# A change to a kernel

A Trainium2 kernel in Tile. Each change is traced through the code before it is run; then its result is given, and at the end why.

## The inputs

From the reference program:

~~~python
kernel_name = 'mk_xattn_seq_d4_seqx_r4_b4bd35'
~~~

The reference program's inputs, by name, type and shape:

~~~text
x: float32 [4, 512, 512]
ctx_2048: float32 [4, 512, 512]
mask_Bx1xSxS2_ff0: float32 [4, 1, 512, 512]
mask_BxS2_ik0: int32 [4, 512]
L0_xattn_Wq: float32 [512, 512]
L0_xattn_bq: float32 [512]
L0_xattn_Wk: float32 [512, 128]
L0_xattn_bk: float32 [128]
L0_xattn_Wv: float32 [512, 128]
L0_xattn_bv: float32 [128]
L0_xattn_Wo: float32 [512, 512]
L0_xattn_bo: float32 [512]
L0_xattn_gamma: float32 [512]
L0_xattn_beta: float32 [512]
L1_xattn_ln1_w: float32 [512]
L1_xattn_ln1_b: float32 [512]
L1_xattn_ln2_w: float32 [512]
L1_xattn_ln2_b: float32 [512]
L1_xattn_maa_x: float32 [512]
L1_xattn_maa_w: float32 [512]
L1_xattn_maa_k: float32 [512]
L1_xattn_maa_v: float32 [512]
L1_xattn_maa_r: float32 [512]
L1_xattn_maa_g: float32 [512]
L1_xattn_maa_w1: float32 [512, 160]
L1_xattn_maa_w2: float32 [5, 32, 512]
L1_xattn_time_decay: float32 [512]
L1_xattn_decay_w1: float32 [512, 64]
L1_xattn_decay_w2: float32 [64, 512]
L1_xattn_faaaa: float32 [32, 16, 1]
L1_xattn_Wr: float32 [512, 512]
L1_xattn_Wk: float32 [512, 512]
L1_xattn_Wv: float32 [512, 512]
L1_xattn_Wg: float32 [512, 512]
L1_xattn_Wo: float32 [512, 512]
L1_xattn_gn_w: float32 [512]
L1_xattn_gn_b: float32 [512]
L1_xattn_fmaa_k: float32 [512]
L1_xattn_fmaa_r: float32 [512]
L1_xattn_fWk: float32 [512, 512]
L1_xattn_fWr: float32 [512, 512]
L1_xattn_fWv: float32 [512, 512]
L2_xattn_ln1_w: float32 [512]
L2_xattn_ln1_b: float32 [512]
L2_xattn_ln2_w: float32 [512]
L2_xattn_ln2_b: float32 [512]
L2_xattn_maa_x: float32 [512]
L2_xattn_maa_w1: float32 [512, 160]
L2_xattn_maa_w2: float32 [5, 32, 512]
L2_xattn_maa_stack: float32 [5, 512]
L2_xattn_time_decay: float32 [512]
L2_xattn_decay_w1: float32 [512, 64]
L2_xattn_decay_w2: float32 [64, 512]
L2_xattn_faaaa: float32 [32, 16]
L2_xattn_Wr: float32 [512, 512]
L2_xattn_Wk: float32 [512, 512]
L2_xattn_Wv: float32 [512, 512]
L2_xattn_Wg: float32 [512, 512]
L2_xattn_Wo: float32 [512, 512]
L2_xattn_gn_w: float32 [512]
L2_xattn_gn_b: float32 [512]
L2_xattn_ffn_maa_k: float32 [512]
L2_xattn_ffn_maa_r: float32 [512]
L2_xattn_ffn_Wk: float32 [512, 512]
L2_xattn_ffn_Wr: float32 [512, 512]
L2_xattn_ffn_Wv: float32 [512, 512]
L3_xattn_q_w: float32 [512, 512]
L3_xattn_q_b: float32 [512]
L3_xattn_kv_w: float32 [512, 1024]
L3_xattn_kv_b: float32 [1024]
L3_xattn_out_w: float32 [512, 512]
L3_xattn_out_b: float32 [512]
L3_xattn_postnorm_w: float32 [512]
L3_xattn_mlp_w1: float32 [512, 2048]
L3_xattn_mlp_b1: float32 [2048]
L3_xattn_mlp_w2: float32 [2048, 512]
L3_xattn_mlp_b2: float32 [512]
~~~

## The kernel

This version passes the check below. Parts that the changes do not touch are left out, as marked.

~~~python
from contextlib import ExitStack
import concourse.bass as bass
import concourse.tile as tile
from concourse import mybir
from concourse._compat import with_exitstack
from concourse.masks import make_identity
F32 = mybir.dt.float32
I32 = mybir.dt.int32
AF = mybir.ActivationFunctionType
ALU = mybir.AluOpType
AX = mybir.AxisListType
PSUM = bass.MemoryType.PSUM
P = 128
B, L, C = 4, 512, 512
KC = C // P
LT = L // P
HS = 16
TS = 256
BUFS = {"mix": 4, "cx": 3}
NW = 4
NVEC = 15
(V_MAAX, V_MAA, V_DECAY, V_LN1W, V_LN1B, V_GNW, V_GNB, V_LN2W, V_LN2B, V_FK, V_FR) = (
    0, 1, 6, 7, 8, 9, 10, 11, 12, 13, 14,
)
@with_exitstack
def tile_xattn_rwkv_perceiver(ctx: ExitStack, tc: tile.TileContext, t: dict, out: bass.AP):
    nc = tc.nc
    const = ctx.enter_context(tc.tile_pool(name="const", bufs=1))
    xpool = ctx.enter_context(tc.tile_pool(name="xres", bufs=1))
# ... lines 30 to 36 stand in the diff
        m = const.tile([P, n], F32, name=name)
        nc.gpsimd.memset(m, 1.0)
        nc.gpsimd.affine_select(
            out=m, in_=m, compare_op=ALU.is_ge, fill=0.0, base=0, pattern=[[-g, n]], channel_multiplier=1
        )
        nc.gpsimd.affine_select(
            out=m, in_=m, compare_op=ALU.is_ge, fill=0.0, base=g - 1, pattern=[[g, n]], channel_multiplier=-1
        )
        return m
    mask16 = group_mask(8, "mask16")
    xn = [[xpool.tile([P, C], F32, name=f"x_{b}_{lt}") for lt in range(LT)] for b in range(B)]
    def load_w(src, name):
        w = wpool.tile([P, KC, C], F32, tag="w", name=name)
        nc.sync.dma_start(w, src.rearrange("(k p) n -> p k n", p=P))
        return w
    def row_bcast(pool, src, n, name):
        r = pool.tile([P, n], F32, name=name)
        nc.sync.dma_start(r, src[None, :].to_broadcast([P, n]))
        return r
    def mm(ps, pairs):
        for i, (lhsT, rhs) in enumerate(pairs):
            nc.tensor.matmul(ps, lhsT, rhs, start=(i == 0), stop=(i == len(pairs) - 1))
    def inv_sqrt(pool, var, n, scale, eps, tag):
        r = pool.tile([P, n], F32, tag=tag, name=tag)
        nc.vector.tensor_scalar(r, var, scale, eps, ALU.mult, ALU.add)
        nc.gpsimd.tensor_tensor(r, r, mhalf[:, :n], ALU.pow)
        return r
    def layer_norm(pool, tiles, eps, dst):
        n = len(tiles)
        mv = pool.tile([P, n, 2], F32, tag="ln_mv", name="ln_mv")
        for i, x in enumerate(tiles):
            st = pool.tile([P, 6], F32, tag="ln_st", name="ln_st", bufs=2)
            nc.vector.bn_stats(st, x)
            nc.vector.bn_aggr(mv[:, i, :], st)
        rstd = inv_sqrt(pool, mv[:, :, 1], n, 1.0, eps, "ln_rs")
        for i, x in enumerate(tiles):
            nc.vector.tensor_scalar(dst[i], x, mv[:, i, 0:1], rstd[:, i : i + 1], ALU.subtract, ALU.mult)
    def layer0():
        NG, NKV, HD = 4, 8, 16
        NR = 4
        with (
            tc.tile_pool(name="l0c", bufs=1) as cp,
            tc.tile_pool(name="l0b", bufs=2) as bp,
            tc.tile_pool(name="l0s", bufs=2) as sp,
            tc.tile_pool(name="l0ps", bufs=4, space=PSUM) as ps_s,
            tc.tile_pool(name="l0pt", bufs=3, space=PSUM) as ps_t,
            tc.tile_pool(name="l0po", bufs=1, space=PSUM) as ps_o,
        ):
# ... lines 85 to 93 left out
            nc.vector.tensor_reduce(pm2, par, AX.X, ALU.add)
            bkm = cp.tile([P, 2], F32, name="bkm")
            nc.vector.tensor_scalar(bkm, pm2, bk, None, ALU.mult)
            nc.vector.tensor_scalar(bq, bq, -0.25, None, ALU.mult)
            st = {}
            def prep(b):
                nonlocal wq, wv, wo, bv, bo, gamma, beta
                d = st[b] = {"q": [None] * NG, "nm": [None] * LT}
                cT = bp.tile([P, KC, L], F32, tag="cT", name="cT", bufs=1)
                nc.sync.dma_start(cT, t["ctxT"][:, b * L : (b + 1) * L].rearrange("(k p) n -> p k n", p=P))
                if wv is None:
# ... lines 105 to 107 left out
                    wq = load_w(t["L0_Wq"], "l0_wq")
                km = d["km"] = bp.tile([P, 2, L], F32, tag="km", name="km")
                pk = ps_s.tile([P, L], F32, tag="s", name="pk")
                mm(pk, [(wk[:, k, :], cT[:, k, :]) for k in range(KC)])
                for a in range(2):
                    nc.scalar.activation(
                        km[:, a, :], pk, AF.Identity, bias=bkm[:, a : a + 1], scale=pm2[:, a : a + 1]
                    )
                yield
# ... lines 117 to 120 left out
                for s in range(LT):
                    mm(
# ... lines 123 to 152 left out
            def scores(u):
# ... lines 154 to 156 left out
                for r in range(NR):
                    rs = slice(32 * r, 32 * r + 32)
                    psc = ps_s.tile([P, L], F32, tag="s", name="psc")
                    nc.tensor.matmul(
# ... lines 161 to 165 left out
                        tile_position=(32 * r, 0),
# ... lines 167 to 178 left out
            def weights(u, scs, aT):
                lt = u[3]
                for s in range(LT):
# ... lines 182 to 184 left out
                    if lt == 0:
                        aT.append(sp.tile([P, NR, L], F32, tag="aT", name="aT", bufs=6))
                    nc.scalar.activation(aT[s][:, :, lt * P : (lt + 1) * P], pt, AF.Exp)
            def values(u, aT, po, ss):
                b, g, a, _ = u
                for s in ss:
                    for r in range(NR):
                        nc.tensor.matmul(
                            po[32 * r : 32 * r + 32, :],
                            st[b]["vp"][:, s, 2 * r + a, :],
# ... lines 195 to 197 left out
                            tile_position=(0, 32 * r),
                        )
            def outputs(u, po):
                b, g, a, _ = u
                d = st[b]
                o1 = sp.tile([P, L], F32, tag="o1", name="o1")
                nc.scalar.copy(o1, po)
                if d["o2"] is None:
                    d["o2"] = sp.tile([P, LT, NR, 2, NG, HD], F32, tag="o2", name="o2", bufs=1)
                pn = ps_t.tile([P, LT, NR, 2 * HD], F32, tag="t", name="pn")
                for lt in range(LT):
                    nc.tensor.transpose(
                        pn[:, lt].rearrange("p r d -> p (r d)"), o1[:, lt * P : (lt + 1) * P], ident
                    )
                rs = sp.tile([P, LT, NR], F32, tag="rs", name="rs")
                nc.vector.reciprocal(rs, pn[:, :, :, HD])
                for lt in range(LT):
                    nc.vector.tensor_tensor(
                        d["o2"][:, lt, :, a, g, :],
                        pn[:, lt, :, :HD],
                        rs[:, lt, :, None].to_broadcast([P, NR, HD]),
                        ALU.mult,
                    )
            def finish(b, lt):
                o2 = st[b]["o2"][:, lt].rearrange("p r a g d -> p (r a g d)")
# ... lines 223 to 225 left out
                y = sp.tile([P, KC, P], F32, tag="o1", name="o3")
                nc.scalar.copy(y, pt)
                pp = ps_s.tile([P, C], F32, tag="s", name="pp")
                mm(pp, [(y[:, k, :], wo[:, k, :]) for k in range(KC)])
                x = xn[b][lt]
                nc.gpsimd.tensor_tensor(x, x, bo, ALU.add)
                nc.vector.tensor_tensor(x, pp, x, ALU.add)
                layer_norm(sp, [x], 1e-6, [x])
                nc.gpsimd.tensor_tensor(x, x, gamma, ALU.mult)
                nc.gpsimd.tensor_tensor(x, x, beta, ALU.add)
            units = [(b, g, a, lt) for b in range(B) for g in range(NG) for a in range(2) for lt in range(LT)]
            NU = len(units) // B
            steps = {0: prep(0)}
            for _ in range(6):
                next(steps[0])
            todo = {}
            aT = po = scs = None
            for i in range(len(units) + 10):
                if i < len(units):
                    b, n = divmod(i, NU)
                    if n == 0:
                        next(steps[b])
                    if n >= NU - 9 and b + 1 < B:
                        if b + 1 not in steps:
                            steps[b + 1] = prep(b + 1)
                        if n >= NU - 9 and n < NU - 3:
                            next(steps[b + 1])
                    new = scores(units[i])
                for f in todo.pop(i, []):
                    f()
                if 0 < i <= len(units):
                    u = units[i - 1]
                    if u[3] == 0:
                        aT = []
                    weights(u, scs, aT)
                    if u[3] == LT - 1:
                        po = ps_o.tile([P, L], F32, tag="o", name="po")
                        todo.setdefault(i + 1, []).append(lambda u=u, aT=aT, po=po: values(u, aT, po, (0, 1)))
                        todo.setdefault(i + 2, []).append(lambda u=u, aT=aT, po=po: values(u, aT, po, (2, 3)))
                        todo.setdefault(i + 3, []).append(lambda u=u, po=po: outputs(u, po))
                        if u[1:3] == (NG - 1, 1):
                            for lt in range(LT):
# ... lines 268 to 277 stand in the diff
            tc.tile_pool(name="rs", bufs=2) as sp,
            tc.tile_pool(name="rpv", bufs=1, space=PSUM) as pvr,
            tc.tile_pool(name="rpy", bufs=1, space=PSUM) as pyp,
            tc.tile_pool(name="rpp", bufs=3, space=PSUM) as pp,
        ):
            k32 = group_mask(32, "k32")
            ksel = lp.tile([P, 4, 32], F32, name="ksel")
            nc.vector.tensor_copy(ksel, k32[:, None, :].to_broadcast([P, 4, 32]))
            kself = ksel.rearrange("p a h -> p (a h)")
            g32 = lp.tile([P, 32], F32, name="g32")
            nc.vector.tensor_reduce(g32, ident.rearrange("p (a h) -> p h a", a=4), AX.X, ALU.add)
            gm32 = lp.tile([P, 32], F32, name="gm32")
            nc.vector.tensor_scalar(gm32, g32, 1.0 / HS, None, ALU.mult)
            vsel = lp.tile([P, 32, 4], F32, name="vsel")
            nc.vector.tensor_copy(vsel, g32[:, :, None].to_broadcast([P, 32, 4]))
            vself = vsel.rearrange("p h a -> p (h a)")
            gsel = lp.tile([P, 4, 32], F32, name="gsel")
            nc.vector.tensor_copy(gsel, g32[:, None, :].to_broadcast([P, 4, 32]))
            gself = gsel.rearrange("p a h -> p (a h)")
            gmean = lp.tile([P, P], F32, name="gmean")
            nc.vector.tensor_scalar(gmean, gself, 1.0 / HS, None, ALU.mult)
            W = [lp.tile([P, 8, TS + 1], F32, name=f"W{i}") for i in range(2)]
            for w_ in W:
                nc.gpsimd.memset(w_[:, :, 0:1], 0.0)
            rp = lp.tile([P, TS], F32, name="rp")
            nc.gpsimd.memset(rp, 0.0)
# ... lines 304 to 306 left out
            def load_small(li):
                n = f"L{li}_"
                d = small[li] = {}
                vec = d["vec"] = lp.tile([P, KC, NVEC], F32, tag="vec", name=n + "vec", bufs=2)
                nc.sync.dma_start(vec, t[n + "vec"].rearrange("(k p) v -> p k v", p=P))
                vk = d["vk"] = lp.tile([P, NI, NVEC], F32, tag="veck", name=n + "veck", bufs=2)
                nc.sync.dma_start(vk, t[n + "vec"].rearrange("(p i) v -> p i v", i=NI))
                u = d["u"] = lp.tile([P, NI], F32, tag="u", name=n + "u", bufs=2)
                nc.sync.dma_start(u, t[n + "u"].rearrange("h (a i) -> (h a) i", i=NI))
                vp = lp.tile([P, NI, NVEC], F32, tag="vecp", name=n + "vecp", bufs=1)
                for a in range(4):
                    nc.sync.dma_start(
                        vp[32 * a : 32 * a + 32], t[n + "vec"].rearrange("(h a i) v -> a h i v", a=4, i=NI)[a]
                    )
                gn = d["gn"] = lp.tile([P, NI, 2], F32, tag="gnv", name=n + "gn", bufs=2)
                nc.vector.tensor_scalar(gn, vp[:, :, V_GNW : V_GNB + 1], 0.5, None, ALU.mult)
                w1 = d["w1"] = lp.tile([P, KC, 160], F32, tag="w1", name=n + "w1")
                nc.sync.dma_start(w1, t[n + "maa_w1"].rearrange("(k p) n -> p k n", p=P))
                w2 = d["w2"] = lp.tile([P, C], F32, tag="w2", name=n + "w2")
                nc.sync.dma_start(w2, t[n + "maa_w2"][0:4].rearrange("f d c -> (f d) c"))
                dw1 = d["dw1"] = lp.tile([P, KC, 64], F32, tag="dw1", name=n + "dw1")
                nc.sync.dma_start(dw1, t[n + "decay_w1"].rearrange("(k p) n -> p k n", p=P))
                dw2 = d["dw2"] = lp.tile([96, C], F32, tag="dw2", name=n + "dw2")
                nc.sync.dma_start(dw2[:64, :], t[n + "decay_w2"])
                nc.sync.dma_start(dw2[64:, :], t[n + "maa_w2"][4])
            def perm(w, i):
# ... lines 333 to 349 stand in the diff
                        for i in range(NT):
                            nc.tensor.transpose(pt[:, a, i, :], z[:, i, (k + a) * P : (k + a + 1) * P], ident)
                    for a in range(2):
                        nc.scalar.activation(
                            xa[:, k + a, 1:],
                            pt[:, a].rearrange("p i l -> p (i l)"),
                            AF.Identity,
                            bias=vec[:, k + a, bi : bi + 1],
                            scale=vec[:, k + a, wi : wi + 1],
                        )
            st = {}
            def mixes(q):
                li, b, hf = units[q]
                n = f"L{li}_"
                if li not in small:
                    load_small(li)
                c = small[li]
                vec, order = c["vec"], orders[li]
# ... lines 368 to 379 stand in the diff
                for k in range(KC):
# ... lines 381 to 386 stand in the diff
                nc.scalar.activation(th[:, 0, :], pm, AF.Tanh)
                pm = pp.tile([P, TS], F32, tag="p", name="pm")
                for k in range(KC):
                    nc.tensor.matmul(
                        pm[64:96],
                        c["w1"][:, k, P:],
                        mix[:, k, :],
                        start=(k == 0),
                        stop=(k == KC - 1),
# ... lines 396 to 402 stand in the diff
                        ms[x] = mp.tile([P, KC, TS], F32, tag="mix", name="mix_" + x, bufs=BUFS["mix"])
                    for k in range(0, KC, 2):
                        pms = {x: pp.tile([P, 2, TS], F32, tag="p", name="pmm") for x in pair}
                        for a in range(2):
                            for x in pair:
                                f = order.index(x)
                                r, w = (32 * f, c["w2"]) if f < 4 else (64, c["dw2"])
                                nc.tensor.matmul(
                                    pms[x][:, a, :],
                                    w[r : r + 32, (k + a) * P : (k + a + 1) * P],
                                    th[r : r + 32, f // 4, :],
                                    start=True,
                                    stop=True,
                                    tile_position=(r, 0),
                                )
                        for x in pair:
                            i = V_MAA + order.index(x)
                            for a in range(2):
                                nc.scalar.activation(
                                    ms[x][:, k + a, :], pms[x][:, a, :], AF.Identity, bias=vec[:, k + a, i : i + 1]
                                )
                def mixed(pair):
# ... lines 425 to 450 stand in the diff
                                mm(pm[:, a, :], [(perm(wx[:, k], i + a), ms[x][:, k, :]) for k in range(KC)])
                                continue
                            for k in range(KC):
                                for j in range(4):
                                    nc.tensor.matmul(
                                        pm[32 * j : 32 * j + 32, a, :],
                                        wx[:, k].rearrange("p (h j i) -> p j i h", j=4, i=NI)[:, j, i + a],
                                        ms[x][:, k, :],
                                        start=(k == 0),
                                        stop=(k == KC - 1),
                                        tile_position=(0, 32 * j),
# ... lines 462 to 510 stand in the diff
                v = st[q]["v"]
                for a in range(4):
                    rs = slice(32 * a, 32 * a + 32)
                    nc.tensor.matmul(
                        vr[:, a].rearrange("p f l -> p (f l)"),
                        vself[rs],
                        flat(v[rs, 2 * e : 2 * e + 2, :]),
                        start=True,
# ... lines 519 to 572 stand in the diff
                c, d = small[li], st[q]
# ... lines 574 to 585 stand in the diff
                        nc.tensor.matmul(
                            var[32 * a : 32 * a + 32],
                            gm32,
                            sq[:, i, NQ * a : NQ * a + NQ],
                            start=(i == 0),
# ... lines 591 to 612 stand in the diff
                        wo[32 * a : 32 * a + 32], t[n + "Wo"].rearrange("(h a i) n -> a h i n", a=4, i=NI)[a]
                    )
                pms = []
                for lt in range(NT):
# ... lines 617 to 623 stand in the diff
            def channels(q):
                li, b, hf = units[q]
# ... lines 626 to 647 stand in the diff
                    pm = pp.tile([P, 2, TS], F32, tag="p", name="pm")
                    for a in range(2):
# ... lines 650 to 694 stand in the diff
        NR = 4
        T2 = 2 * P
        with (
            tc.tile_pool(name="l3c", bufs=1) as cp,
            tc.tile_pool(name="l3b", bufs=1) as bp,
            tc.tile_pool(name="l3s", bufs=2) as sp,
            tc.tile_pool(name="l3ps", bufs=4, space=PSUM) as ps_s,
            tc.tile_pool(name="l3pt", bufs=3, space=PSUM) as ps_t,
            tc.tile_pool(name="l3po", bufs=1, space=PSUM) as ps_o,
        ):
            cols = cp.tile([P, KC, 3], F32, name="cols3")
            nc.sync.dma_start(cols, t["L3_cols"].rearrange("(k p) v -> p k v", p=P))
            nc.vector.tensor_scalar(cols[:, :, 0], cols[:, :, 0], -1.0 / HD, None, ALU.mult)
# ... lines 708 to 713 left out
            st = [{} for _ in range(B)]
            def begin(b):
                d = st[b]
# ... lines 717 to 719 left out
                nc.sync.dma_start(mi, t["mask3"][b : b + 1, :].to_broadcast([P, L]))
                nm = d["nm"] = bp.tile([P, 2, L], F32, tag="nm", name="nm", bufs=2)
                nc.vector.tensor_scalar(nm[:, 0], mi, 0.0, 1e30, ALU.is_equal, ALU.mult)
                nc.gpsimd.memset(nm[:, 1], 0.0)
                xT = d["xT"] = bp.tile([P, KC, L], F32, tag="xT", name="xT")
                for k in range(KC):
                    pt = ps_s.tile([P, L], F32, tag="s", name="ptx")
                    for i in range(LT):
                        nc.tensor.transpose(pt[:, i * P : (i + 1) * P], xn[b][i][:, k * P : (k + 1) * P], ident)
                    nc.scalar.copy(xT[:, k, :], pt)
                    if k % 2:
                        yield
            def prep(b, m):
                d = st[b]
                ms = slice(m * P, (m + 1) * P)
                w3 = {}
                for x in "qkv":
                    w3[x] = bp.tile([P, KC, P], F32, tag="w3" + x, name="w3" + x, bufs=2)
                    nc.sync.dma_start(w3[x], t["L3_W" + x][:, ms].rearrange("(k p) n -> p k n", p=P))
                q = d["q", m] = bp.tile([P, L], F32, tag="q", name="q", bufs=2)
                pm = ps_s.tile([P, L], F32, tag="s", name="pq")
                mm(pm, [(w3["q"][:, k, :], d["xT"][:, k, :]) for k in range(KC)])
                nc.scalar.activation(q, pm, AF.Identity, bias=cols[:, m, 0:1], scale=-1.0 / HD)
                yield
                kT = d["k", m] = bp.tile([P, 2, L], F32, tag="kT", name="kT", bufs=2)
                v = d["v", m] = bp.tile([P, NB, P], F32, tag="v", name="v", bufs=2)
                for a, src in enumerate((d["cT"], d["xT"])):
                    pm = ps_s.tile([P, L], F32, tag="s", name="pk")
                    mm(pm, [(w3["k"][:, k, :], src[:, k, :]) for k in range(KC)])
                    nc.scalar.activation(kT[:, a, :], pm, AF.Identity, bias=cols[:, m, 1:2])
                    yield
                    pm = ps_s.tile([P, LT, P], F32, tag="s", name="pv")
                    for j in range(LT):
                        mm(pm[:, j, :], [(src[:, k, j * P : (j + 1) * P], w3["v"][:, k, :]) for k in range(KC)])
                    nc.vector.tensor_copy(v[:, a * LT : (a + 1) * LT, :], pm)
                    yield
            def scores(g, a):
                b, m, lt = g
                d = st[b]
                if a == 0:
                    d["mx"] = sp.tile([P, 2, NR], F32, tag="mx", name="mx", bufs=3)
                    d["sm"] = sp.tile([P, NR], F32, tag="sm", name="sm", bufs=3)
                    d["sc"] = [sp.tile([P, 2, L], F32, tag="sc", name="sc", bufs=8) for _ in range(NR)]
                mx = d["mx"]
                ps = []
                for r in range(NR):
                    rs = slice(32 * r, 32 * r + 32)
                    psc = ps_s.tile([P, L], F32, tag="s", name="psc")
                    nc.tensor.matmul(
                        psc,
                        d["q", m][rs, lt * P : (lt + 1) * P],
                        d["k", m][rs, a, :],
                        start=True,
                        stop=True,
                        tile_position=(32 * r, 0),
                    )
                    ps.append(psc)
                for r in range(NR):
                    nc.vector.tensor_tensor_reduce(
# ... lines 779 to 783 left out
                        ALU.add,
# ... lines 785 to 787 left out
            def weights(g):
                d = st[g[0]]
                mx, sm, scs = d["mx"], d["sm"], d["sc"]
                rs = sp.tile([P, NR], F32, tag="rs", name="rs", bufs=3)
# ... lines 792 to 814 left out
            sums = []
            def summed():
                v, s, aT, po = sums.pop(0)
                for r in range(NR):
                    nc.tensor.matmul(
                        po[32 * r : 32 * r + 32, :],
                        v[:, s, 32 * r : 32 * r + 32],
                        aT[:, r, :],
                        start=(s == 0),
                        stop=(s == NB - 1),
                        tile_position=(0, 32 * r),
                    )
# ... lines 827 to 832 left out
            def finish(b):
# ... lines 834 to 837 left out
                for h in range(L // T2):
                    aos = []
                    for lt in range(2 * h, 2 * h + 2):
# ... lines 841 to 849 left out
                        rstd = inv_sqrt(sp, ss, 1, 1.0 / C, 1e-6, "rms")
# ... lines 851 to 904 left out
            for i, g in enumerate(groups + [None]):
                if g and g[2] == 0:
                    for _ in early:
                        pass
                    b, m, _ = g
# ... lines 910 to 942 left out
def _layout(a):
# ... lines 944 to 957 left out
    for li in (1, 2):
# ... lines 959 to 975 left out
    kv, kb = a[p + "kv_w"].reshape(C, C, 2), a[p + "kv_b"].reshape(C, 2)
# ... lines 977 to 997 left out
~~~

## The check

Each version is built for the chip and then run in the instruction-level simulator with its race detector on. The run must end, and the outputs must be finite and agree with the reference within bounds. A version can fail by a data race, a semaphore race, a deadlock, NaN or inf, wrong values, a read of memory that it has not written, or a refusal by the build. The simulator fills memory that was never written with NaN and refuses most reads of bytes that still belong to an earlier tile. Tile gives a tile its slot at its first write; tiles of one tag take their slots in the order in which the code first writes them, while other ready work may be reordered; a deadlock over slots is found when the kernel is built.

## Change 1, to the kernel above

~~~diff
--- before.py
+++ after.py
@@ -30,7 +30,7 @@
     wpool = ctx.enter_context(tc.tile_pool(name="w", bufs=NW))
     ident = const.tile([P, P], F32, name="ident")
     make_identity(nc, ident)
-    mhalf = const.tile([P, P], F32, name="mhalf")
+    mhalf = const.tile([P, TS // 4], F32, name="mhalf")
     nc.gpsimd.memset(mhalf, -0.5)
     def group_mask(n, name):
         g = P // n
@@ -268,10 +268,16 @@
                                 todo.setdefault(i + 4 + lt, []).append(lambda b=u[0], lt=lt: finish(b, lt))
                 scs = new
     def recurrent():
+        E = mybir.EngineType
+        with tc.manual_schedule(engines={E.PE, E.DVE, E.Activation, E.Pool}):
+            recurrent_layers()
+    def recurrent_layers():
         NI = 4
         NT = TS // P
         units = [(li, b, hf) for li in (1, 2) for b in range(B) for hf in range(L // TS)]
         orders = {1: "wkvrg", 2: "kwvrg"}
+        G = 2 * NI
+        EARLY, MID, LATE = range(3)
         with (
             tc.tile_pool(name="rl", bufs=1) as lp,
             tc.tile_pool(name="rm", bufs=2) as mp,
@@ -333,17 +339,19 @@
                 return w.rearrange("p (m i) -> p i m", i=NI)[:, i]
             def flat(a):
                 return a.rearrange("p a l -> p (a l)")
-            def normed(tag, tiles, vec, xa, wi, bi):
+            def stats(tag, tiles):
                 mv = sp.tile([P, NT, 2], F32, tag="mv_" + tag, name="ln_mv")
                 for i, x in enumerate(tiles):
                     s6 = sp.tile([P, 6], F32, tag="ln_st", name="ln_st", bufs=4)
                     nc.vector.bn_stats(s6, x)
                     nc.vector.bn_aggr(mv[:, i, :], s6)
-                rstd = inv_sqrt(sp, mv[:, :, 1], NT, 1.0, 1e-5, "rs_" + tag)
-                yield
+                return mv, inv_sqrt(sp, mv[:, :, 1], NT, 1.0, 1e-5, "rs_" + tag)
+            def scaled(tag, tiles, mv, rstd):
                 z = mp.tile([P, NT, C], F32, tag=tag, name="z", bufs=BUFS[tag])
                 for i, x in enumerate(tiles):
                     nc.vector.tensor_scalar(z[:, i], x, mv[:, i, 0:1], rstd[:, i : i + 1], ALU.subtract, ALU.mult)
+                return z
+            def turned(z, vec, xa, wi, bi):
                 for k in range(0, KC, 2):
                     pt = pp.tile([P, 2, NT, P], F32, tag="p", name="ptn")
                     for a in range(2):
@@ -368,12 +376,17 @@
                 d = st[q] = {}
                 full = [P, NI, TS]
                 xa = mp.tile([P, KC, TS + 1], F32, tag="xa", name="xa", bufs=1)
-                yield from normed("mix", xn[b][hf * NT : (hf + 1) * NT], vec, xa, V_LN1W, V_LN1B)
+                tiles = xn[b][hf * NT : (hf + 1) * NT]
+                mv, rstd = stats("mix", tiles)
+                yield -10, LATE
+                z = scaled("mix", tiles, mv, rstd)
+                yield -9, EARLY
+                turned(z, vec, xa, V_LN1W, V_LN1B)
                 nc.scalar.copy(xa[:, :, 0], stT[:, :, b, 1] if hf == 0 else st[q - 1]["last"])
                 last = d["last"] = sp.tile([P, KC], F32, tag="last", name="last")
                 nc.scalar.copy(last, xa[:, :, TS])
                 cur = xa[:, :, 1:]
-                yield
+                yield -9, LATE
                 sx = mp.tile([P, KC, TS], F32, tag="sx", name="sx", bufs=1)
                 nc.vector.tensor_tensor(sx, xa[:, :, :TS], cur, ALU.subtract)
                 mix = mp.tile([P, KC, TS], F32, tag="mix", name="mixx", bufs=BUFS["mix"])
@@ -381,6 +394,7 @@
                     nc.vector.scalar_tensor_tensor(
                         mix[:, k], sx[:, k], vec[:, k, V_MAAX : V_MAAX + 1], cur[:, k], ALU.mult, ALU.add
                     )
+                yield -8, EARLY
                 th = sp.tile([P, 2, TS], F32, tag="th", name="th", bufs=1)
                 pm = pp.tile([P, TS], F32, tag="p", name="pm")
                 mm(pm, [(c["w1"][:, k, :P], mix[:, k, :]) for k in range(KC)])
@@ -396,7 +410,6 @@
                         tile_position=(0, 64),
                     )
                 nc.scalar.activation(th[64:96, 1, :], pm[64:96], AF.Tanh)
-                yield
                 ms = {}
                 def second(pair):
                     for x in pair:
@@ -425,26 +438,10 @@
                     for x in pair:
                         nc.vector.tensor_tensor(ms[x], ms[x], sx, ALU.mult)
                         nc.gpsimd.tensor_tensor(ms[x], ms[x], cur, ALU.add)
-                def decays():
-                    dst = d["w"] = mp.tile(full, F32, tag="o_w", name="o_w")
-                    pm = pp.tile([P, TS], F32, tag="p", name="pm")
-                    mm(pm[:64], [(c["dw1"][:, k], ms["w"][:, k, :]) for k in range(KC)])
-                    td = sp.tile([64, TS], F32, tag="td", name="td", bufs=1)
-                    nc.scalar.activation(td, pm[:64], AF.Tanh)
+                def product(x):
+                    dst = d[x] = mp.tile(full, F32, tag="o_" + x, name="o_" + x)
+                    wx = load_w(t[n + "W" + x], n + "w" + x)
                     for i in range(0, NI, 2):
-                        pm = pp.tile([P, 2, TS], F32, tag="p", name="pm")
-                        for a in range(2):
-                            mm(pm[:, a, :], [(perm(c["dw2"][:64], i + a), td)])
-                        for a in range(2):
-                            nc.scalar.activation(
-                                dst[:, i + a, :], pm[:, a, :], AF.Exp, bias=c["vk"][:, i + a, V_DECAY : V_DECAY + 1]
-                            )
-                def product(x, half=None):
-                    if half != 1:
-                        d[x] = mp.tile(full, F32, tag="o_" + x, name="o_" + x)
-                        ws[x] = load_w(t[n + "W" + x], n + "w" + x)
-                    dst, wx = d[x], ws[x]
-                    for i in range(0, NI, 2) if half is None else (2 * half,):
                         pm = pp.tile([P, 2, TS], F32, tag="p", name="pm")
                         for a in range(2):
                             if x in "kr":
@@ -462,49 +459,67 @@
                                     )
                         if x == "g":
                             nc.scalar.activation(dst[:, i : i + 2, :], pm, AF.Tanh, scale=0.5)
-                            gate[:] = flat(dst[:, i : i + 2, :]), flat(pm)
+                            gates.append((flat(dst[:, i : i + 2, :]), flat(pm)))
                         else:
                             nc.scalar.copy(dst[:, i : i + 2, :], pm)
-                ws, gate = {}, []
-                def gated():
-                    dst, pm = gate
-                    nc.vector.scalar_tensor_tensor(dst, dst, 1.0, pm, ALU.add, ALU.mult)
+                gates = []
+                yield -8, LATE
                 second("wk")
-                yield
+                yield -7, EARLY
+                second("vr")
+                yield -7, LATE
                 mixed("wk")
-                second("vr")
-                yield
+                yield -6, LATE
+                pm = pp.tile([P, TS], F32, tag="p", name="pm")
+                mm(pm[:64], [(c["dw1"][:, k], ms["w"][:, k, :]) for k in range(KC)])
+                td = sp.tile([64, TS], F32, tag="td", name="td", bufs=1)
+                nc.scalar.activation(td, pm[:64], AF.Tanh)
                 mixed("vr")
-                decays()
+                yield -5, EARLY
+                dst = d["w"] = mp.tile(full, F32, tag="o_w", name="o_w")
+                for i in range(0, NI, 2):
+                    pm = pp.tile([P, 2, TS], F32, tag="p", name="pm")
+                    for a in range(2):
+                        mm(pm[:, a, :], [(perm(c["dw2"][:64], i + a), td)])
+                    for a in range(2):
+                        nc.scalar.activation(
+                            dst[:, i + a, :], pm[:, a, :], AF.Exp, bias=c["vk"][:, i + a, V_DECAY : V_DECAY + 1]
+                        )
+                yield -5, MID
                 product("k")
+                yield -5, LATE
                 second("g")
-                yield
+                yield -4, MID
+                product("v")
+                yield -4, LATE
                 mixed("g")
-                product("v")
+                yield -3, MID
                 product("r")
-                yield
-                ruk = mp.tile(full, F32, tag="mix", name="ruk", bufs=BUFS["mix"])
-                for i in range(NI):
-                    nc.vector.scalar_tensor_tensor(
-                        ruk[:, i], d["r"][:, i], c["u"][:, i : i + 1], d["k"][:, i], ALU.mult, ALU.mult
-                    )
-                al = pp.tile([P, TS], F32, tag="p", name="al")
-                mm(al, [(kself, ruk[:, i, :]) for i in range(NI)])
-                product("g", 0)
-                yield
-                gated()
-                product("g", 1)
-                y = d["y"] = mp.tile(full, F32, tag="y", name="y")
-                nc.vector.tensor_tensor(y, d["v"], al[:, None, :].to_broadcast(full), ALU.mult)
-                yield
-                gated()
                 if hf == 0:
                     S = d["S"] = sp.tile([P, NI, HS], F32, tag="S", name="S")
                     nc.sync.dma_start(
                         S.rearrange("p s t -> p (s t)"),
                         t["ctx"][b, 2 : 2 + HS, :].rearrange("s (q f) -> (s q) f", f=NI * HS),
                     )
-            late = []
+                yield -2, MID
+                product("g")
+                yield -2, LATE
+                for dst, pm in gates:
+                    nc.vector.scalar_tensor_tensor(dst, dst, 1.0, pm, ALU.add, ALU.mult)
+                yield 0, LATE
+                ruk = mp.tile(full, F32, tag="mix", name="ruk", bufs=BUFS["mix"])
+                for i in range(NI):
+                    nc.vector.scalar_tensor_tensor(
+                        ruk[:, i], d["r"][:, i], c["u"][:, i : i + 1], d["k"][:, i], ALU.mult, ALU.mult
+                    )
+                yield 1, EARLY
+                pm = pp.tile([P, TS], F32, tag="p", name="al")
+                mm(pm, [(kself, ruk[:, i, :]) for i in range(NI)])
+                al = sp.tile([P, TS], F32, tag="al", name="al", bufs=1)
+                nc.scalar.copy(al, pm)
+                yield 1, LATE
+                y = d["y"] = mp.tile(full, F32, tag="y", name="y")
+                nc.vector.tensor_tensor(y, d["v"], al[:, None, :].to_broadcast(full), ALU.mult)
             vrs = {}
             def repeated(q, e):
                 vr = vrs[q, e] = pvr.tile([P, 4, 2, TS], F32, tag="vr", name="vr")
@@ -519,54 +534,59 @@
                         stop=True,
                         tile_position=(32 * a, 0),
                     )
-            def scan(q, e, i):
-                li, b, hf = units[q]
+            kvs = {}
+            def begun(g):
+                q, e, i = place(g)
                 d = st[q]
-                if hf:
+                if units[q][2]:
                     d["S"] = st[q - 1]["S"]
-                S = d["S"].rearrange("p i (q e f) -> p i e q f", e=2, f=2)
-                while late:
-                    late.pop(0)()
-                if (q, e) not in vrs:
-                    repeated(q, e)
-                w_ = W[i % 2]
-                full = [P, 8, TS]
-                nc.scalar.activation(w_[:, :, 1:], d["w"][:, i : i + 1, :].to_broadcast(full), AF.Exp, scale=-1.0)
-                kv = mp.tile([P, 8, TS + 1], F32, tag="kv", name="kv")
-                kv4 = kv.rearrange("p (q f) l -> p q f l", f=2)
-                nc.scalar.copy(kv4[:, :, :, 0], S[:, i, e])
+                nc.scalar.activation(
+                    W[g % 2][:, :, 1:], d["w"][:, i : i + 1, :].to_broadcast([P, 8, TS]), AF.Exp, scale=-1.0
+                )
+                kv = kvs[g] = mp.tile([P, 8, TS + 1], F32, tag="kv", name="kv")
+                nc.scalar.copy(quarters(kv)[:, :, :, 0], states(q)[:, i, e])
+            def place(g):
+                q, j = divmod(g, G)
+                return q, j // NI, j % NI
+            def quarters(kv):
+                return kv.rearrange("p (q f) l -> p q f l", f=2)
+            def states(q):
+                return st[q]["S"].rearrange("p i (q e f) -> p i e q f", e=2, f=2)
+            def scan(g):
+                q, e, i = place(g)
+                d = st[q]
+                kv, full = kvs[g], [P, 8, TS]
                 nc.vector.tensor_tensor(
                     kv[:, :, 1:],
                     vrs[q, e].rearrange("p q f l -> p (q f) l"),
                     d["k"][:, i : i + 1, :].to_broadcast(full),
                     ALU.mult,
                 )
-                if i == NI - 1 and (e == 0 or q + 1 < len(units)):
-                    repeated(*((q, 1) if e == 0 else (q + 1, 0)))
-                nc.vector.tensor_tensor_scan(flat(kv), flat(w_), flat(kv), 0.0, ALU.mult, ALU.add)
-                if hf == 0:
-                    nc.scalar.copy(S[:, i, e], kv4[:, :, :, TS])
+                nc.vector.tensor_tensor_scan(flat(kv), flat(W[g % 2]), flat(kv), 0.0, ALU.mult, ALU.add)
                 nc.vector.tensor_tensor(
                     kv[:, :, :TS], kv[:, :, :TS], d["r"][:, i : i + 1, :].to_broadcast(full), ALU.mult
                 )
+            def summed(g):
+                q, e, i = place(g)
+                d = st[q]
+                kv = kvs.pop(g)
+                if units[q][2] == 0:
+                    nc.scalar.copy(states(q)[:, i, e], quarters(kv)[:, :, :, TS])
                 if i == 0:
                     d["py"] = pyp.tile([P, 2, TS], F32, tag="y", name="py")
-                py = d["py"]
-                def sums():
-                    for a in range(4):
-                        nc.tensor.matmul(
-                            py[32 * a : 32 * a + 32],
-                            k32,
-                            kv[:, 2 * a : 2 * a + 2, :TS],
-                            start=(i == 0),
-                            stop=(i == NI - 1),
-                            tile_position=(0, 32 * a),
-                        )
-                late.append(sums)
-                if i == NI - 1:
-                    ye = d["y"][:, 2 * e : 2 * e + 2, :]
-                    after.append(lambda: nc.vector.tensor_tensor(ye, py, ye, ALU.add))
-            after = []
+                for a in range(4):
+                    nc.tensor.matmul(
+                        d["py"][32 * a : 32 * a + 32],
+                        k32,
+                        kv[:, 2 * a : 2 * a + 2, :TS],
+                        start=(i == 0),
+                        stop=(i == NI - 1),
+                        tile_position=(0, 32 * a),
+                    )
+            def taken(g):
+                q, e, i = place(g)
+                ye = st[q]["y"][:, 2 * e : 2 * e + 2, :]
+                nc.vector.tensor_tensor(ye, st[q]["py"], ye, ALU.add)
             def outputs(q):
                 li, b, hf = units[q]
                 n = f"L{li}_"
@@ -574,12 +594,16 @@
                 y = d["y"]
                 NQ = TS // 4
                 full = [P, NI, TS]
-                mean = pp.tile([P, TS], F32, tag="p", name="mean")
-                mm(mean, [(gmean, y[:, i, :]) for i in range(NI)])
-                yield
+                pm = pp.tile([P, TS], F32, tag="p", name="pmean")
+                mm(pm, [(gmean, y[:, i, :]) for i in range(NI)])
+                mean = sp.tile([P, TS], F32, tag="mean", name="mean", bufs=1)
+                nc.scalar.copy(mean, pm)
+                yield 9, LATE
                 nc.vector.tensor_tensor(y, y, mean[:, None, :].to_broadcast(full), ALU.subtract)
+                yield 10, EARLY
                 sq = mp.tile(full, F32, tag="cx", name="sq", bufs=BUFS["cx"])
                 nc.scalar.activation(sq, y, AF.Square)
+                yield 10, LATE
                 var = pp.tile([P, NQ], F32, tag="p", name="var")
                 for i in range(NI):
                     for a in range(4):
@@ -591,22 +615,24 @@
                             stop=(i == NI - 1),
                             tile_position=(0, 32 * a),
                         )
-                yield
                 rstd = inv_sqrt(sp, var, NQ, 1.0, 1e-5, "gn_rs")
-                yield
-                yield
                 for a in range(4):
                     rs = slice(32 * a, 32 * a + 32)
-                    nc.scalar.copy(rp[rs, NQ * a : NQ * a + NQ], rstd[rs])
-                bc = pp.tile([P, TS], F32, tag="p", name="bc")
-                mm(bc, [(gself, rp)])
-                yield
+                    nc.gpsimd.tensor_copy(rp[rs, NQ * a : NQ * a + NQ], rstd[rs])
+                yield 13, EARLY
+                pm = pp.tile([P, TS], F32, tag="p", name="pbc")
+                mm(pm, [(gself, rp)])
+                bc = sp.tile([P, TS], F32, tag="mean", name="bc", bufs=1)
+                nc.scalar.copy(bc, pm)
+                yield 13, LATE
                 nc.vector.tensor_tensor(y, y, bc[:, None, :].to_broadcast(full), ALU.mult)
+                yield 14, EARLY
                 for i in range(NI):
                     nc.scalar.activation(
                         y[:, i, :], y[:, i, :], AF.Identity, bias=c["gn"][:, i, 1:2], scale=c["gn"][:, i, 0:1]
                     )
                 nc.gpsimd.tensor_tensor(y, y, d["g"], ALU.mult)
+                yield 15, MID
                 wo = wpool.tile([P, NI, C], F32, tag="w", name=n + "wo")
                 for a in range(4):
                     nc.sync.dma_start(
@@ -617,7 +643,7 @@
                     pm = pp.tile([P, C], F32, tag="p", name="pm")
                     mm(pm, [(y[:, i, lt * P : (lt + 1) * P], wo[:, i, :]) for i in range(NI)])
                     pms.append(pm)
-                yield
+                yield 15, LATE
                 for lt in range(NT):
                     x = xn[b][hf * NT + lt]
                     nc.vector.tensor_tensor(x, pms[lt], x, ALU.add)
@@ -626,22 +652,28 @@
                 n = f"L{li}_"
                 vec, d = small[li]["vec"], st[q]
                 xs = xn[b][hf * NT : (hf + 1) * NT]
+                mv, rstd = stats("cx", xs)
+                yield 20, LATE
+                z = scaled("cx", xs, mv, rstd)
+                yield 22, EARLY
                 xc = mp.tile([P, KC, TS + 1], F32, tag="xc", name="xc", bufs=1)
-                yield from normed("cx", xs, vec, xc, V_LN2W, V_LN2B)
+                turned(z, vec, xc, V_LN2W, V_LN2B)
                 nc.scalar.copy(xc[:, :, 0], stT[:, :, b, 0] if hf == 0 else st[q - 1]["lastc"])
                 last = d["lastc"] = sp.tile([P, KC], F32, tag="lastc", name="lastc")
                 nc.scalar.copy(last, xc[:, :, TS])
                 cur = xc[:, :, 1:]
-                yield
+                yield 23, LATE
                 sx = mp.tile([P, KC, TS], F32, tag="sxc", name="sxc", bufs=1)
                 nc.vector.tensor_tensor(sx, xc[:, :, :TS], cur, ALU.subtract)
-                xk = mp.tile([P, KC, TS], F32, tag="cx", name="xk", bufs=BUFS["cx"])
-                xr = mp.tile([P, KC, TS], F32, tag="cx", name="xr", bufs=BUFS["cx"])
-                for dst, i in ((xk, V_FK), (xr, V_FR)):
+                def shifted(name, i):
+                    dst = mp.tile([P, KC, TS], F32, tag="cx", name=name, bufs=BUFS["cx"])
                     for k in range(KC):
                         nc.vector.scalar_tensor_tensor(
                             dst[:, k], sx[:, k], vec[:, k, i : i + 1], cur[:, k], ALU.mult, ALU.add
                         )
+                    return dst
+                xk = shifted("xk", V_FK)
+                yield 24, MID
                 kk = mp.tile([P, KC, TS], F32, tag="cx", name="kk", bufs=BUFS["cx"])
                 fk = load_w(t[n + "fWk"], n + "fk")
                 for m in range(0, KC, 2):
@@ -650,45 +682,59 @@
                         mm(pm[:, a, :], [(fk[:, k, (m + a) * P : (m + a + 1) * P], xk[:, k, :]) for k in range(KC)])
                     nc.scalar.activation(kk[:, m : m + 2, :], pm, AF.Relu)
                     nc.scalar.activation(kk[:, m : m + 2, :], kk[:, m : m + 2, :], AF.Square, scale=0.5**0.5)
-                yield
+                yield 24, LATE
+                xr = shifted("xr", V_FR)
+                yield 25, MID
                 fr = load_w(t[n + "fWr"], n + "fr")
-                fv = load_w(t[n + "fWv"], n + "fv")
+                rr = flat(xr).rearrange("p (i c) -> p i c", i=NT)
                 prs = []
                 for lt in range(NT):
                     pr = pp.tile([P, C], F32, tag="p", name="pr")
                     mm(pr, [(xr[:, k, lt * P : (lt + 1) * P], fr[:, k, :]) for k in range(KC)])
                     prs.append(pr)
-                rr = flat(xr).rearrange("p (i c) -> p i c", i=NT)
                 for lt in range(NT):
                     nc.scalar.activation(rr[:, lt], prs[lt], AF.Tanh, scale=0.5)
-                yield
+                yield 26, MID
+                fv = load_w(t[n + "fWv"], n + "fv")
                 pvs = []
                 for lt in range(NT):
                     ls = slice(lt * P, (lt + 1) * P)
                     pv = pp.tile([P, C], F32, tag="p", name="pv")
                     mm(pv, [(kk[:, k, ls], fv[:, k, :]) for k in range(KC)])
                     pvs.append(pv)
-                yield
+                yield 26, LATE
                 for lt in range(NT):
                     nc.vector.scalar_tensor_tensor(rr[:, lt], rr[:, lt], 1.0, pvs[lt], ALU.add, ALU.mult)
+                yield 27, LATE
+                for lt in range(NT):
                     nc.gpsimd.tensor_tensor(xs[lt], xs[lt], rr[:, lt], ALU.add)
-            nq, G = len(units), 8
-            sides = []
-            for q in range(nq):
-                sides += [(G * q - 10, 2, mixes(q)), (G * q + 9, 0, outputs(q)), (G * q + 19, 1, channels(q))]
-            for g in range(-10, G * nq + 25):
-                now, after[:] = after[:], []
-                if 0 <= g < G * nq:
-                    q, j = divmod(g, G)
-                    scan(q, j // NI, j % NI)
-                while late and g >= G * nq:
-                    late.pop(0)()
-                for f in now:
-                    f()
-                for s0, _, gen in sorted(sides, key=lambda x: x[1]):
-                    if g >= s0:
-                        next(gen, None)
-                sides = [x for x in sides if g < x[0] + 20]
+            steps = {}
+            def follow(q, at, gen):
+                g, ph = at
+                steps.setdefault((G * q + g, ph), []).append((q, gen))
+            for q in range(len(units)):
+                follow(q, (-11, LATE), mixes(q))
+                follow(q, (9, EARLY), outputs(q))
+                follow(q, (19, LATE), channels(q))
+            end = G * len(units)
+            for g in range(-11, end + 28):
+                if g == -1:
+                    begun(0)
+                if 0 <= g < end - 1:
+                    begun(g + 1)
+                if 0 < g <= end:
+                    summed(g - 1)
+                if 0 <= g < end:
+                    scan(g)
+                for ph in (EARLY, MID, LATE):
+                    for q, gen in steps.pop((g, ph), ()):
+                        at = next(gen, None)
+                        if at:
+                            follow(q, at, gen)
+                    if ph == EARLY and -1 <= g < end - 1 and g % NI == NI - 1:
+                        repeated(*place(g + 1)[:2])
+                    if ph == MID and 0 < g <= end and g % NI == 0:
+                        taken(g - 1)
     def layer3():
         NH, HD, N = 16, 32, 2 * L
         NB = N // P
~~~

### Trace

1. Hunks in order.
 - `mhalf` shrinks from [P,128] to [P,64].
 - `recurrent` now runs its body inside `tc.manual_schedule(engines={PE, DVE, Activation, Pool})`. G = 8 and the phases EARLY, MID, LATE are named.
 - `normed` splits into `stats`, `scaled` and `turned`.
 - `mixes` yields (step, phase) pairs; tags `mix`, `xa`, `sx`, `th`, PSUM tag `p`.
 - `decays` is inlined, `product` loses its halves, and `gates` keeps two PSUM tiles. `al` is copied to SBUF.
 - `scan` splits into `begun`, `scan`, `summed`, `taken`; tags `kv`, `vr`, `y`, arrays `W`, state `S`.
 - `outputs` copies `mean` and `bc` to SBUF. The `rp` copies move to Pool.
 - `channels` is reordered over tag `cx`.
 - The driver uses a `steps` dictionary.

2. `mhalf`: does any slice pass 64 columns? `mhalf[:, :n]` in the printed calls has n = 1, n = NT = 2, or NQ = TS // 4 = 64. All fit. Pool reads `r` and `mhalf`, both in SBUF; only the DVE `tensor_scalar` reads `var` from PSUM.

3. PSUM space: `vr` is [P,4,2,256] fp32 = 8192 bytes, 4 banks; `py` is 2048 bytes, 1 bank; `pp` has 3 tiles of one bank. That is 8 banks of 8, so it fits exactly.

4. Tag `p`, three slots: can two held tiles plus others lock up? At offset 26, MID writes two `pv` tiles that LATE frees. The LATE list there is: offset -6 of unit q+4 (queued at the previous LATE), offset 10 of q+2 (queued at EARLY), offset 26 of q (queued at MID). The -6 step takes the third slot and ACT's Tanh frees it; `var` takes it next and the DVE `tensor_scalar` in `inv_sqrt` frees it; then the `pv` readers run. Tile allocates from free slots, so this closes. At offset -2, `product("g")` holds two tiles from MID to LATE, and the only other LATE work, offset -10 `scaled`, takes no PSUM.

5. Tag `mix`, four slots: `ruk` of q is written at 0 LATE; w and k of q+1 come at its -8 LATE, the same g; v and r come at 1 EARLY. Does that make five? In the g = 8q LATE list, q's entry was queued at -2 LATE, before q+1's, queued at 0 EARLY. So at the next EARLY the `al` matmuls of q stand before `second("vr")` of q+1. `ruk` is released by PE work earlier in the order, and four suffice.

6. Tag `cx`, three slots: at offset 26 EARLY `sq` of q+2 joins `kk` and `xr`; `xk` was last read at 24 MID. That makes three. `z` of q+1 comes at 28 LATE, after `xr` ends at 27 LATE. `mean` and `bc` share one slot, written at 9 and 13 and read in the same step's LATE; the next unit writes at 17. Closed.

7. State `S`: `begun(8)` at g = 7 reads S(0,0), which `summed(0)` wrote at g = 1. `begun(15)` at g = 14 reads what `summed(7)` wrote at g = 8. `S` is loaded at offset -3, ahead of `begun(0)` at g = -1. `W[g % 2]`: `begun(2)` at g = 1 rewrites `W[0]`, last read by scan(0) at g = 0. `vr` is rewritten at g = 3 EARLY, after scan(3) in the same trip. `py` is read by `taken` at g = 4 MID, and the next `py` starts in `summed(4)` at g = 5. These close.

8. Tag `kv`: `mp.tile([P, 8, TS + 1], F32, tag="kv", name="kv")` names no bufs, and its pool is the one called "rm": `tc.tile_pool(name="rm", bufs=2) as mp`. So there are two slots. Is a third tile ever needed before one is released?
 - g = -1: `begun(0)` writes kv0 with `nc.scalar.copy(quarters(kv)[:, :, :, 0], ...)`: slot 0.
 - g = 0: `begun(1)` writes kv1: slot 1. No `summed` runs, since `if 0 < g <= end` is false. scan(0) works on kv0.
 - g = 1: the order is `begun(g + 1)`, then `summed(g - 1)`, then `scan(g)`. `begun(2)` first writes kv2 with an ACT copy. Both slots are held; kv0 still has readers to come.

9. Which engines are those readers on? `summed(0)` runs, for `units[0][2] == 0`, `nc.scalar.copy(states(q)[:, i, e], quarters(kv)[:, :, :, TS])` on ACT, then four matmuls on PE. The matmuls alone would not lock, since PE is not behind ACT's copy. The ACT state copy is behind it. The copy into kv2 waits for kv0's release; the release waits for the state copy; the state copy stands after the copy into kv2 on the same queue. The Trainium skill states that ScalarE's queue is strict FIFO, so an issued copy that waits blocks all behind it.

10. Can the order be changed to escape this? In the removed code the driver was left to ordinary scheduling, and the old scan ran the pending sums and its own state copy ahead of the next kv write: `nc.scalar.copy(S[:, i, e], kv4[:, :, :, TS])` was in the same call. Now `engines={E.PE, E.DVE, E.Activation, E.Pool}` includes Activation, so the written order is evidently what ACT is meant to follow. The inner workings of `manual_schedule` are not printed; if it let ACT move the state copy ahead, the wait would resolve. Its name and the phase-by-phase layout point to a kept order.

11. Rest of the driver: the last step is offset 27 of unit 15, g = end + 19, inside `range(-11, end + 28)`. Each yield names a later (step, phase), so no generator is lost. `o_g` is read by Pool at 14 EARLY, before q+2 writes at 14 MID. The `rp` copies on Pool keep the same partitions and touch only SBUF.

12. Weighing: numerics, bounds and PSUM space show no fault. The one that remains is the two-slot `kv` rotation at g = 1, where ACT's write of kv2 precedes ACT's own last read of kv0. With ACT's order kept this cycle is certain, and it recurs through every hf = 0 unit. A deadlock over slots is found when the kernel is built, so the forecast is a deadlock, with doubt only about how strictly the schedule is kept.

Verdict before the run: it deadlocks (chance of passing: 14 in 100).

### Result

The version deadlocked.

~~~text
DeadlockException: Deadlock detected!
Tile S_10010 (needed by I-10011, InstDMACopy from kernel.py::500) is waiting for a slot of tag 'S' (without tag= or offset=, a tile's tag is its name) of pool 'rs' (bufs=2); all of that tag's slots are held by S_8013, S_8903.
Tile L2_w1_11813 (needed by I-11814, InstDMACopy from kernel.py::330) is waiting for a slot of tag 'w1' of pool 'rl' (bufs=1); all of that tag's slots are held by L1_w1_7753.
Tile L2_w2_11815 (needed by I-11816, InstDMACopy from kernel.py::332) is waiting for a slot of tag 'w2' of pool 'rl' (bufs=1); all of that tag's slots are held by L1_w2_7755.
Tile L2_dw1_11817 (needed by I-11818, InstDMACopy from kernel.py::334) is waiting for a slot of tag 'dw1' of pool 'rl' (bufs=1); all of that tag's slots are held by L1_dw1_7757.
Tile L2_dw2_11819 (needed by I-11820, InstDMACopy from kernel.py::336) is waiting for a slot of tag 'dw2' of pool 'rl' (bufs=1); all of that tag's slots are held by L1_dw2_7759.
Tile L1_wk_8748 (needed by I-8749, InstDMACopy from kernel.py::50) is waiting for a slot of tag 'w' of pool 'w' (bufs=4); all of that tag's slots are held by L1_wg_8453, L1_wk_8277, L1_wr_8408, L1_wv_8322.
Tile kv_8181 (needed by I-8182, InstTensorCopy from kernel.py::547) is waiting for a slot of tag 'kv' (without tag= or offset=, a tile's tag is its name) of pool 'rm' (bufs=2); all of that tag's slots are held by kv_8103, kv_8135.
Tile pmm_8211 (needed by I-8213, InstMatmult from kernel.py::423) is waiting for a slot of tag 'p' of pool 'rpp' (bufs=3); all of that tag's slots are held by al_8192, pmm_8201, pmm_8202.
If the tiles on a line above must be live at the same time, raise bufs= for their tag or give some of them another tag.
  line 1040, in kernel: with tile.TileContext(nc) as tc:
~~~

## Trying a fix

Steps 8 and 9 found it: `kv_8181` is kv2, held off by `kv_8103` and `kv_8135` at bufs=2. The `p` line, with `al_8192`, follows from the stalled ACT queue. `summed(g - 1)` must precede `begun(g + 1)`; a third 8224-byte slot would strain SBUF.

~~~diff
--- before.py
+++ after.py
@@ -721,8 +721,8 @@
                 if g == -1:
                     begun(0)
+                if 0 < g <= end:
+                    summed(g - 1)
                 if 0 <= g < end - 1:
                     begun(g + 1)
-                if 0 < g <= end:
-                    summed(g - 1)
                 if 0 <= g < end:
                     scan(g)
~~~

In written order kv g-1 now ends before kv g+1 begins, so two slots suffice. The same count gives at most four tiles for `mix`, three for `cx` and `p`, two for `S`, and one each for `vr` and `py`. The state copy still follows the read of its old value. What remains open is a fault hidden by the lock: the Pool copies into `rp` from `rstd` slices that start at other partitions than the Pool power. A pass is likely. Chance of passing: 84 in 100.

The patched version passed the check.

The run confirms that the new order closes the slot wait and that no second fault shows in the check; it was not run on a chip. The patch cures the fault for the check. It gives up only the issue of `begun(g + 1)` ahead of `summed(g - 1)`. "must precede" is too strong: at bufs=2 only the state copy has to come first, so moving that copy alone is another place, untested. The SBUF strain rests partly on left-out lines.

## Why change 1 failed

The rule that decides the case is that written order is kept on the engines listed in `tc.manual_schedule(engines={E.PE, E.DVE, E.Activation, E.Pool})`. A write that waits for a slot then blocks any later reader of the old tile on its own engine. The workings of that call are not printed, but the message fits the rule, and so does the patch, which changes only the written order and passes.

Before the change no such order was imposed, and `scan` ran the pending `sums` and its own state copy ahead of the next `kv` write.

On a chip. The build stops while the instructions are being ordered, so no program exists and nothing reaches a chip.

On a chip. The build stops while the instructions are being ordered, so no program exists and nothing reaches a chip.

The trace in hindsight. The forecast was right. Steps 8 and 9 decided it. Recounted and found right: 8 PSUM banks; `begun(15)` reading what `summed(7)` wrote at g = 8; the last step at 8·15 + 27 = 147 = end + 19.

Step 10 left open how strictly `manual_schedule` keeps the order. The deadlock shows that the state copy was not moved ahead. Step 9's remark that the matmuls alone would not lock was not tested by a run. The `p`, `mix` and `cx` counts of steps 4 to 6 are supported by the patched version, which keeps those tags and sizes and passed. The trace named no second fault, and none showed.

To carry over. When a change puts an engine under a manual schedule and splits a loop body into stages, list for each tag the first write of the tile that reuses a slot and the last readers of the tile it replaces. With `bufs=2` and the first write of tile g + 1 on the same engine as a reader of tile g - 1, that reader must be written first if tile g still holds the other slot. A reader on another engine locks as well if it depends on work that stands behind that write.
